# A change to a kernel

A Trainium2 kernel in Tile for eight cores. Each change is traced through the code before it is run; then its result is given, and at the end why.

## The inputs

From the reference program:

~~~python
kernel_name = 'mk_perceiver_d1_seqx_r4_1b18ce'
~~~

The reference program's inputs, by name, type and shape, before any split over the cores:

~~~text
x: bfloat16 [16, 64, 256]
ctx_1024: bfloat16 [16, 1601, 256]
L0_xattn_Wq: bfloat16 [256, 256]
L0_xattn_bq: bfloat16 [256]
L0_xattn_Wk: bfloat16 [256, 256]
L0_xattn_bk: bfloat16 [256]
L0_xattn_Wv: bfloat16 [256, 256]
L0_xattn_bv: bfloat16 [256]
L0_xattn_Wo: bfloat16 [256, 256]
L0_xattn_bo: bfloat16 [256]
L0_attn_W_in: bfloat16 [1160, 256]
L0_attn_W_conv: bfloat16 [512, 1, 4]
L0_attn_b_conv: bfloat16 [512]
L0_attn_A_log: bfloat16 [8, 64, 64]
L0_attn_D: bfloat16 [8, 64]
L0_attn_dt_bias: bfloat16 [8]
L0_attn_norm_w: bfloat16 [512]
L0_attn_W_out: bfloat16 [256, 512]
L0_ffn_Ws1: bfloat16 [256, 1024]
L0_ffn_bs1: bfloat16 [1024]
L0_ffn_Ws2: bfloat16 [512, 256]
L0_ffn_bs2: bfloat16 [256]
L0_ffn_We1: bfloat16 [12, 256, 1536]
L0_ffn_be1: bfloat16 [12, 1536]
L0_ffn_We2: bfloat16 [12, 768, 256]
L0_ffn_be2: bfloat16 [12, 256]
L0_ffn_Wr: bfloat16 [256, 12]
L0_ffn_br: bfloat16 [12]
~~~

## The kernel

This version passes the check below. Parts that the changes do not touch are left out, as marked.

~~~python
from contextlib import ExitStack
import numpy as np
import concourse.bass as bass
from concourse import mybir
F32 = mybir.dt.float32
F16 = mybir.dt.float16
BF16 = mybir.dt.bfloat16
I32 = mybir.dt.int32
AF = mybir.ActivationFunctionType
ALU = mybir.AluOpType
AX = mybir.AxisListType
ENG = mybir.EngineType
SCHED = {ENG.PE, ENG.Activation, ENG.DVE, ENG.Pool}
PSUM = bass.MemoryType.PSUM
DEBUG = None
S = 1601
SPAD = 1616
NB = 2
E = 12
NWARM = 9
KACT = ((0, 2), (1, 0), (1, 1), (1, 2))
DVEADD = ((0, 0), (0, 1), (7, 0), (12, 1), (13, 0))
NEARLY = 9
def input_shard_spec():
    ax = ("core_a", "core_b", "hbm")
    return {"x": (ax, None, None), "ctx_1024": (ax, None, None)}
KPLAN = (
# ... lines 28 to 30 left out
def _consts():
# ... lines 32 to 53 left out
    return c, h, np.tile(g, (128, 1)), tri
def kernel(tc, ins, outs):
    nc = tc.nc
    out = outs[0]
    I = {k.replace("L0_", ""): v for k, v in ins.items()}
# ... lines 59 to 63 left out
    with ExitStack() as top:
        const = top.enter_context(tc.tile_pool(name="const", bufs=1))
        small = top.enter_context(tc.tile_pool(name="small", bufs=2))
        wp = top.enter_context(tc.tile_pool(name="ffnw", bufs=1))
        mp = top.enter_context(tc.tile_pool(name="mamw", bufs=1))
        x_sb = const.tile([128, 256], BF16, name="x_sb")
        nc.sync.dma_start(out=x_sb[:], in_=I["x"].rearrange("b l d -> (b l) d"))
        wq = const.tile([128, 2, 256], BF16, name="wq")
        nc.scalar.dma_start(out=wq[:], in_=I["xattn_Wq"].rearrange("(c p) n -> p c n", p=128))
        chh = const.tile([128, 656], F16, name="chh")
        nc.scalar.dma_start(out=chh[:, 0:128], in_=ch_d[:, 0:128])
        rowsQ = const.tile([4, 128], BF16, name="rowsQ")
        nc.scalar.dma_start(out=rowsQ[0:2, :], in_=I["xattn_bq"].rearrange("(c p) -> c p", p=128))
        nc.scalar.dma_start(out=rowsQ[2:4, :], in_=I["xattn_bk"].rearrange("(c p) -> c p", p=128))
        wk = const.tile([128, 2, 256], BF16, name="wk")
        nc.scalar.dma_start(out=wk[:], in_=I["xattn_Wk"].rearrange("(c p) n -> p c n", p=128))
        cf = const.tile([128, 96], F32, name="cf")
# ... lines 81 to 91 left out
        mhalf = const.tile([128, 1], F32, name="mhalf")
        nc.gpsimd.memset(mhalf[:], -0.5)
        mhalf = mhalf[:]
        warm = const.tile([128, 512], BF16, name="warm")
        nc.gpsimd.memset(warm[:], 0.0)
        nc.scalar.activation(out=small.tile([128, 1], F32, name="tbl")[:], in_=mhalf, func=AF.Exp)
        identb = const.tile([128, 128], BF16, name="identb")
        rz = const.tile([128, 1032], BF16, name="rz")
        nc.gpsimd.memset(rz[:], 0.0)
        be2 = const.tile([128, 256], BF16, name="be2")
        wtT = const.tile([128, 128], F16, name="wtT")
        ast = mp.tile([128, 8, 128], BF16, name="ast")
        xE = mp.tile([128, 2, 7, 2, 16], F16, name="xE")
        cz = mp.tile([128, 64, 32], F16, name="cz")
        rowsA = const.tile([128, 128], BF16, name="rowsA")
        rowsB = const.tile([28, 128], BF16, name="rowsB")
        be1v = I["ffn_be1"].rearrange("e (c p) -> (e c) p", p=128)
        def load_w(name, shape, src, eng, pool=const, dtype=BF16):
            t = pool.tile(shape, dtype, name=name)
            eng.dma_start(out=t[:], in_=src)
            return t
        def row(name):
            return I[name].rearrange("(a n) -> a n", a=1)
        ctx_pool_cm = tc.tile_pool(name="ctxp", bufs=1)
        ctx_pool = ctx_pool_cm.__enter__()
        ctxT = [ctx_pool.tile([128, 2, SPAD], BF16, name=f"ctxT{b}") for b in range(NB)]
        wv = load_w("wv", [128, 2, 256], I["xattn_Wv"].rearrange("(c p) n -> p c n", p=128), nc.scalar)
        winT = mp.tile([128, 2, 1168], BF16, name="winT")
        woutT = mp.tile([128, 4, 256], BF16, name="woutT")
        def load_ctx(b):
            for s0, s1 in ((0, 512), (512, 1024), (1024, 1600)):
                nc.sync.dma_start_transpose(out=ctxT[b][:, :, s0:s1], in_=I["ctx_1024"][b, s0:s1, :])
            for c in range(2):
                nc.sync.dma_start(out=ctxT[b][:, c, 1600:1601], in_=I["ctx_1024"][b, 1600:1601, c * 128 : (c + 1) * 128].rearrange("a p -> p a"))
        load_ctx(0)
        wcr = ctx_pool.tile([128, 512, 4], BF16, name="wcr")
        nc.sync.dma_start(out=wcr[:], in_=I["attn_W_conv"].rearrange("d (a o) k -> a o d k", a=1)[:, 0].to_broadcast([128, 512, 4]))
        wcb = ctx_pool.tile([128, 4, 512], BF16, name="wcb")
# ... lines 130 to 145 left out
        wo = const.tile([128, 2, 256], BF16, name="wo")
        for c in range(2):
            nc.sync.dma_start(out=wo[64 * c : 64 * c + 64], in_=I["xattn_Wo"][128 * c : 128 * c + 128, :].rearrange("(u q) n -> q u n", u=2))
        Dbc = mp.tile([128, 512], BF16, name="Dbc")
# ... lines 150 to 153 left out
        nc.sync.dma_start(out=rowsB[0:16, :], in_=be1v[128:144, :])
        def heat(ps, n):
            for _ in range(n):
                nc.tensor.matmul(ps[:], warm[:, 0:128], warm[:], start=True, stop=True)
        def layernorm(x_ap, name, dtype=F16):
            st = small.tile([128, 6], F32, name="ln_st")
            nc.vector.bn_stats(out=st[:], in_=x_ap)
            mv = small.tile([128, 2], F32, name="ln_mv")
            nc.vector.bn_aggr(out=mv[:], in_=st[:])
            rs = small.tile([128, 1], F32, name="ln_rs")
            ve = small.tile([128, 1], F32, name="ln_ve")
            nc.vector.tensor_scalar(out=ve[:], in0=mv[:, 1:2], scalar1=1e-5, scalar2=None, op0=ALU.add)
            nc.gpsimd.tensor_tensor(out=rs[:], in0=ve[:], in1=mhalf, op=ALU.pow)
            xn = const.tile([128, 256], dtype, name=name)
            nc.vector.tensor_scalar(out=xn[:], in0=x_ap, scalar1=mv[:, 0:1], scalar2=rs[:], op0=ALU.subtract, op1=ALU.mult)
            return xn
        vecs = const.tile([128, 160], F32, name="vecs")
# ... lines 171 to 176 left out
        with ExitStack() as st:
            pre = st.enter_context(tc.tile_pool(name="preps", bufs=1, space=PSUM))
            heat(pre.tile([128, 512], F32, name="wps"), NWARM)
            qn = layernorm(x_sb[:], "qn")
            nc.vector.tensor_copy(out=identb[:], in_=ident)
            vps = pre.tile([128, 4], BF16, name="vps")
            nc.tensor.transpose(vps[:], rowsQ[:], identb[:4, :4])
            tp = pre.tile([128, 2, 128], F16, name="tp")
            for c in range(2):
                nc.tensor.transpose(tp[:, c, :], qn[:, c * 128 : (c + 1) * 128], ident)
            qnT = const.tile([128, 2, 128], F16, name="qnT")
            nc.vector.tensor_copy(out=qnT[:], in_=tp[:])
            nc.vector.tensor_copy(out=vecs[:, 156:160], in_=vps[:])
            qbd = [const.tile([128, 2, 256], F16, name=f"qbd{b}") for b in range(NB)]
            qpss = []
            for c in range(2):
                qps = pre.tile([128, 128], F32, name=f"qps{c}")
# ... lines 194 to 196 left out
            qsb = const.tile([128, 2, 128], F16, name="qsb")
            for c in range(2):
                nc.vector.tensor_copy(out=qsb[:, c, :], in_=qpss[c][:, :])
            def prep_q(b):
                for c in range(2):
                    nc.vector.scalar_tensor_tensor(
                        out=qbd[b][:, c, :].rearrange("p (h l) -> p h l", h=4),
                        in0=qsb[:, c, b * 64 : (b + 1) * 64].unsqueeze(1).to_broadcast([128, 4, 64]),
                        scalar=bq[:, c : c + 1],
                        in1=bm.unsqueeze(2).to_broadcast([128, 4, 64]),
                        op0=ALU.add,
                        op1=ALU.mult,
                    )
            prep_q(0)
        wcv = mp.tile([128, 2, 4, 512], F16, name="wcv")
        wof = mp.tile([128, 4, 256], F16, name="wof")
        Dp = mp.tile([128, 512], F16, name="Dp")
        at_e = mp.tile([128, 8, 128], F16, name="at_e")
        pm = mp.tile([128, 128], F32, name="pm")
        identf = const.tile([128, 128], F32, name="identf")
        wrf = const.tile([128, 2, E], F32, name="wrf")
        wts = const.tile([128, 16], F32, name="wts")
        def prep_conv(ci, k):
            nc.vector.tensor_tensor(
                out=wcv[:, ci, k, :].rearrange("p (g h d) -> p g h d", g=4, h=8),
                in0=winT[:, ci, 512:1024].rearrange("p (h g d) -> p g h d", h=8, g=4),
                in1=wcb[:, k].rearrange("p (g h d) -> p g h d", g=4, h=8),
                op=ALU.mult,
            )
        def prep_out(c):
            nc.gpsimd.tensor_scalar(out=wof[:, c, :], in0=woutT[:, c, :], scalar1=nw[:, c : c + 1], scalar2=1.0, op0=ALU.mult, op1=ALU.mult)
        def prep_misc():
            nc.gpsimd.tensor_scalar(
                out=Dp[:].rearrange("p (g h d) -> p h g d", g=4, h=8), in0=Dbc[:].rearrange("p (h g d) -> p h g d", h=8, g=4), scalar1=0.5, scalar2=1.0, op0=ALU.mult, op1=ALU.mult
            )
            nc.gpsimd.tensor_copy(out=wrf[:], in_=wr[:])
            nc.gpsimd.memset(wts[:], 0.0)
            nc.gpsimd.memset(wts[:, E : E + 1], 1.0)
        def prep_a():
            nc.scalar.activation(out=at_e[:], in_=ast[:], func=AF.Exp)
# ... lines 237 to 255 left out
        def load_expert(e, pool):
            we1.append(load_w(f"we1_{e}", [128, 2, 1536], I["ffn_We1"][e].rearrange("(c p) n -> p c n", p=128), nc.sync, pool))
            we2.append(load_w(f"we2_{e}", [128, 6, 256], I["ffn_We2"][e].rearrange("(c p) n -> p c n", p=128), nc.sync, pool))
# ... lines 259 to 261 left out
        flag = const.tile([128, 8], F32, name="flag")
        def prep_flag():
            nc.vector.tensor_reduce(out=flag[:, 0:1], in_=sbig[:, 0:16].rearrange("p a b -> p (a b)"), axis=AX.X, op=ALU.max)
            nc.vector.tensor_reduce(out=flag[:, 2:3], in_=sbig[:, 0:16].rearrange("p a b -> p (a b)"), axis=AX.X, op=ALU.min)
# ... lines 266 to 270 left out
        attT = const.tile([128, 2, 128], F16, name="attT")
# ... lines 272 to 278 left out
        def emit_diag(b, acc, work):
            tmp = work.tile([128, 2, 64], F32, name="dtmp")
            nc.vector.tensor_scalar(out=tmp[:], in0=acc[:, :, 0:64], scalar1=par[0], scalar2=None, op0=ALU.mult)
            nc.vector.scalar_tensor_tensor(out=attT[:, :, b * 64 : (b + 1) * 64], in0=acc[:, :, 64:128], scalar=par[1], in1=tmp[:], op0=ALU.mult, op1=ALU.add)
        def attention_shifted():
            with ExitStack() as st:
                sp = st.enter_context(tc.tile_pool(name="ssps", bufs=1, space=PSUM))
                kp = st.enter_context(tc.tile_pool(name="skps", bufs=1, space=PSUM))
                ap = st.enter_context(tc.tile_pool(name="saps", bufs=1, space=PSUM))
                work = st.enter_context(tc.tile_pool(name="swork", bufs=1))
                for b in range(NB):
                    acc = ap.tile([128, 2, 128], F32, name="sacc")
                    nc.tensor.matmul(acc[:].rearrange("p c n -> p (c n)"), warm[:, 0:128], warm[:, 0:256], start=True, stop=False, skip_group_check=True)
                    def tile(keys, r, last):
                        kps = kp.tile([128, 2, 128], F32, name="skp")
                        kt = work.tile([128, 2, 128], F16, name="skt")
                        for c in range(2):
                            for ci in range(2):
                                nc.tensor.matmul(kps[:, c, :r], wk[:, ci, c * 128 : (c + 1) * 128], ctxT[b][:, ci, keys], start=ci == 0, stop=ci == 1)
                            nc.vector.tensor_scalar(out=kt[:, c, :r], in0=kps[:, c, :r], scalar1=bk[:, c : c + 1], scalar2=None, op0=ALU.add)
                        sps = sp.tile([128, 1024], F32, name="ssp")
                        for c in range(2):
                            for u in range(2):
                                ks = slice(64 * u, 64 * u + 64)
                                o = u * 512 + c * 256
                                nc.tensor.matmul(sps[:r, o : o + 256], kt[ks, c, :r], qbd[b][ks, c, :], start=True, stop=True, tile_position=(64 * u, 0))
                        mx = work.tile([128, 16], BF16, name="smx")
                        nc.vector.tensor_reduce(out=mx[:r], in_=sps[:r, :].rearrange("p (h l) -> p h l", l=64), axis=AX.X, op=ALU.max)
                        sh = work.tile([128, 1024], F32, name="ssh")
                        nc.vector.tensor_tensor(
                            out=sh[:r].rearrange("p (h l) -> p h l", l=64),
                            in0=sps[:r].rearrange("p (h l) -> p h l", l=64),
                            in1=mx[:r].unsqueeze(2).to_broadcast([r, 16, 64]),
                            op=ALU.subtract,
                        )
                        ee = work.tile([128, 1024], BF16, name="see")
                        nc.scalar.activation(out=ee[:r], in_=sh[:r], func=AF.Exp)
                        sm = work.tile([128, 16], F32, name="ssm")
                        nc.vector.tensor_reduce(out=sm[:r], in_=ee[:r].rearrange("p (h l) -> p h l", l=64), axis=AX.X, op=ALU.add)
                        nc.vector.reciprocal(out=sm[:r], in_=sm[:r])
                        vps = kp.tile([128, 256], F32, name="svp")
                        nc.tensor.matmul(vps[:r], ones[:, :r], bv.rearrange("p (c u q) -> p u c q", c=2, u=2), start=True, stop=False)
                        for ci in range(2):
                            nc.tensor.matmul(vps[:r], ctxT[b][:, ci, keys], wv[:, ci, :].rearrange("p (c u q) -> p u c q", c=2, u=2), start=False, stop=ci == 1)
                        vv = work.tile([128, 256], BF16, name="svv")
                        nc.vector.tensor_tensor(
                            out=vv[:r].rearrange("p (h d) -> p h d", d=16),
                            in0=vps[:r].rearrange("p (h d) -> p h d", d=16),
                            in1=sm[:r].unsqueeze(2).to_broadcast([r, 16, 16]),
                            op=ALU.mult,
                        )
                        for c in range(2):
                            for j in range(4):
                                h0 = c * 8 + 2 * j
                                nc.tensor.matmul(
                                    acc[32 * j : 32 * j + 32, c, :],
                                    vv[:r, h0 * 16 : h0 * 16 + 32],
                                    ee[:r, h0 * 64 : h0 * 64 + 128],
                                    start=False,
                                    stop=last,
                                    tile_position=(0, 32 * j),
                                    skip_group_check=True,
                                )
# ... lines 342 to 345 left out
        def attention(sbig):
            with ExitStack() as st:
                sp = st.enter_context(tc.tile_pool(name="sps", bufs=2, space=PSUM))
                kp = st.enter_context(tc.tile_pool(name="kps", bufs=1, space=PSUM))
                vp = st.enter_context(tc.tile_pool(name="vps", bufs=2, space=PSUM))
                ap = st.enter_context(tc.tile_pool(name="aps", bufs=1, space=PSUM))
                work = st.enter_context(tc.tile_pool(name="awork", bufs=2))
                kts, kpss, ees, e1s, e2s, recs, vvs, accs = {}, {}, {}, {}, {}, {}, {}, {}
                def emit_kmm(b, g, c):
                    n = min(512, S - 512 * g)
                    if c == 0:
                        kts[b, g] = work.tile([128, 2, 512], F16, name="kt", bufs=3)
                    if (b, g, c) in ((0, 0, 1), (0, 1, 1)):
                        kps = vp.tile([128, 2, 256], F32, name="vps").rearrange("p t d -> p (t d)")
                    else:
                        kps = kp.tile([128, 512], F32, name="kps")
                    kpss[b, g, c] = kps
                    for ci in range(2):
                        nc.tensor.matmul(kps[:, :n], wk[:, ci, c * 128 : (c + 1) * 128], ctxT[b][:, ci, g * 512 : g * 512 + n], start=ci == 0, stop=ci == 1)
                def emit_kev(b, g, c):
                    n = min(512, S - 512 * g)
                    kt, kps = kts[b, g], kpss.pop((b, g, c))
                    if c == 0 or (b, g) in KACT:
                        nc.scalar.activation(out=kt[:, c, :n], in_=kps[:, :n], func=AF.Identity, bias=bk[:, c : c + 1])
                    else:
                        nc.vector.tensor_scalar(out=kt[:, c, :n], in0=kps[:, :n], scalar1=bk[:, c : c + 1], scalar2=None, op0=ALU.add)
                def emit_s(k, i):
                    b, g, t0, nt, r, n = steps[k]
                    if i == 0:
                        ees[k] = work.tile([128, 2, 1024], BF16, name="ee", bufs=5)
                    kt, s0 = kts[b, g], t0 + i * 128
                    sps = sp.tile([128, 1024], F32, name="sps")
# ... lines 378 to 389 left out
                def emit_add(k, i):
                    b, g, t0, nt, r, n = steps[k]
                    if i == 0:
                        e1s[k] = work.tile([128, 2, 16, 32], BF16, name="e1", bufs=3)
                    e4 = ees[k][:r, i, :].rearrange("p (h l) -> p h l", l=64)
                    eng = nc.vector if (k, i) in DVEADD else nc.gpsimd
                    eng.tensor_tensor(out=e1s[k][:r, i], in0=e4[:, :, 0:32], in1=e4[:, :, 32:64], op=ALU.add)
                def emit_v(k):
                    b, g, t0, nt, r, n = steps[k]
                    vps = vp.tile([128, 2, 256], F32, name="vps")
                    bvp = bv.rearrange("p (c u q) -> p u c q", c=2, u=2)
                    for i in range(nt):
                        s0 = g * 512 + t0 + i * 128
                        nc.tensor.matmul(vps[:r, i, :], ones[:, :r], bvp, start=True, stop=False)
                        for ci in range(2):
                            nc.tensor.matmul(vps[:r, i, :], ctxT[b][:, ci, s0 : s0 + r], wv[:, ci, :].rearrange("p (c u q) -> p u c q", c=2, u=2), start=False, stop=ci == 1)
                    return vps
                def emit_e2(k):
                    b, g, t0, nt, r, n = steps[k]
                    e2s[k] = work.tile([128, 2, 16, 16], BF16, name="e2")
                    nc.vector.tensor_tensor(out=e2s[k][:r, :nt], in0=e1s[k][:r, :nt, :, 0:16], in1=e1s[k][:r, :nt, :, 16:32], op=ALU.add)
                def sums(k):
                    b, g, t0, nt, r, n = steps[k]
                    idx = b * 13 + g * 4 + t0 // 128
                    return sbig[:r, idx : idx + nt, :]
                def emit_sum(k):
                    b, g, t0, nt, r, n = steps[k]
                    nc.vector.tensor_reduce(out=sums(k), in_=e2s[k][:r, :nt], axis=AX.X, op=ALU.add)
                def emit_rec(k):
                    b, g, t0, nt, r, n = steps[k]
                    recs[k] = work.tile([128, 2, 16], F32, name="rec")
                    nc.vector.reciprocal(out=recs[k][:r, :nt], in_=sums(k))
                def emit_vv(k, vps):
                    b, g, t0, nt, r, n = steps[k]
                    vvs[k] = work.tile([128, 2, 256], BF16, name="vv")
                    nc.vector.tensor_tensor(
                        out=vvs[k][:r, :nt].rearrange("p t (h d) -> p t h d", d=16),
                        in0=vps[:r, :nt].rearrange("p t (h d) -> p t h d", d=16),
                        in1=recs[k][:r, :nt].unsqueeze(3).to_broadcast([r, nt, 16, 16]),
                        op=ALU.mult,
                    )
                def emit_attn(k):
                    b, g, t0, nt, r, n = steps[k]
                    if b not in accs:
                        accs[b] = ap.tile([128, 2, 128], F32, name="acc")
# ... lines 435 to 459 left out
                for k in range(ns + 3):
# ... lines 461 to 484 left out
                    if k > ns:
                        heat(kp.tile([128, 512], F32, name="kps"), 5 if k == ns + 1 else 4)
# ... lines 487 to 492 left out
        sbig = const.tile([128, 26, 16], F32, name="sbig")
# ... lines 494 to 500 left out
        bad = const.tile([128, 2], F16, name="bad")
        nc.vector.scalar_tensor_tensor(out=bad[:], in0=flag[:, 2:4], scalar=1e-30, in1=flag[:, 4:6], op0=ALU.is_lt, op1=ALU.add)
        badi = const.tile([1, 1], I32, name="badi")
        with tc.tile_pool(name="flps", bufs=1, space=PSUM) as fp:
            fps = fp.tile([1, 1], F32, name="fps")
# ... lines 506 to 508 left out
            vps2 = fp.tile([128, 128], BF16, name="vps2")
            nc.tensor.transpose(vps2[:], rowsA[:], identb[:])
            nc.scalar.copy(out=vecs[:, 0:128], in_=vps2[:])
            vps3 = fp.tile([128, 28], BF16, name="vps3")
# ... lines 513 to 516 left out
            wps = fp.tile([128, 2, 8], BF16, name="wps")
# ... lines 518 to 524 left out
        x1 = const.tile([128, 256], F32, name="x1")
        with tc.tile_pool(name="x1ps", bufs=1, space=PSUM) as pp:
            ps = pp.tile([128, 256], F32, name="x1p")
# ... lines 528 to 531 left out
        def dump(t):
            o = const.tile([128, 256], BF16, name="dump")
            nc.vector.tensor_copy(out=o[:], in_=t)
            nc.sync.dma_start(out=out.rearrange("b l d -> (b l) d")[0:128, :], in_=o[:])
        if DEBUG == "x1":
            return dump(x1[:])
        x2 = const.tile([128, 256], F32, name="x2")
        man = tc.manual_schedule(engines=SCHED)
        man.__enter__()
        with ExitStack() as st:
            dram = st.enter_context(tc.tile_pool(name="dram", bufs=1, space=bass.MemoryType.DRAM))
            mw = st.enter_context(tc.tile_pool(name="mwork", bufs=1, reuse_waits="tile"))
            tw = st.enter_context(tc.tile_pool(name="twork", bufs=2, reuse_waits="tile"))
            yp = st.enter_context(tc.tile_pool(name="yps", bufs=1, space=PSUM, reuse_waits="tile"))
            yps = yp.tile([128, 512], F32, name="yps")
            zps = yp.tile([128, 512], F32, name="zps")
            sps = ExitStack()
            pp = sps.enter_context(tc.tile_pool(name="mps", bufs=1, space=PSUM, reuse_waits="tile"))
            dbp = pp.tile([128, 512], F32, name="dbp")
            dps = pp.tile([128, 8], F32, name="dps")
            nc.tensor.matmul(dps[:], ones, dtb_row, start=True, stop=False)
            xps = pp.tile([128, 512], F32, name="xps")
# ... lines 554 to 556 left out
            tp = [pp.tile([128, 128], F16, name=f"tp1{c}") for c in range(2)]
# ... lines 558 to 563 left out
            def perm(ci, k):
                return xE[:, ci, k : k + 4].rearrange("p q b j -> p (q b j)")
            for ci in range(2):
                nc.tensor.matmul(dps[:], perm(ci, 3), winT[:, ci, 1152:1160], start=False, stop=ci == 1)
            bcps = pp.tile([128, 2, 64], F32, name="bcps")
# ... lines 569 to 582 left out
            mxv = mw.tile([128, 8], F32, name="mxv")
            av = mw.tile([128, 8], F32, name="av")
            nc.vector.tensor_scalar(out=mxv[:], in0=dps[:], scalar1=0.0, scalar2=None, op0=ALU.max)
            nc.vector.scalar_tensor_tensor(out=av[:], in0=mxv[:], scalar=-2.0, in1=dps[:], op0=ALU.mult, op1=ALU.add)
            eu = mw.tile([128, 8], F32, name="eu")
            nc.scalar.activation(out=eu[:], in_=av[:], func=AF.Exp)
            lu = mw.tile([128, 8], F32, name="lu")
            nc.scalar.activation(out=lu[:], in_=eu[:], func=AF.Ln, bias=1.0)
            bt = mw.tile([128, 64], F32, name="bt")
# ... lines 592 to 596 left out
            dtk = mw.tile([128, 8], F32, name="dtk")
            nc.vector.tensor_tensor(out=dtk[:], in0=mxv[:], in1=lu[:], op=ALU.add)
            dx = mw.tile([128, 64, 8], F16, name="dx")
            dtb = mw.tile([128, 64, 8], F16, name="dtb")
# ... lines 601 to 613 left out
            th = tw.tile([128, 512], F32, name="th", tag="t")
# ... lines 615 to 617 left out
            mms = [mw.tile([128, 16, t1 - t0, 8], F16, name=f"mm{i}") for i, (t0, t1) in enumerate(spans)]
# ... lines 619 to 627 left out
            xin = mw.tile([128, 512], F16, name="xin")
            nc.vector.scalar_tensor_tensor(out=xin[:], in0=th[:], scalar=1.0, in1=xps[:], op0=ALU.add, op1=ALU.mult)
            xd = dram.tile([128, 512], F16, name="xd")
            nc.sync.dma_start(out=xd[:], in_=xin[:])
            zs = mw.tile([128, 512], F16, name="zs")
            thz = tw.tile([128, 512], F32, name="thz", tag="t")
            yd = mw.tile([128, 512], F16, name="yd")
            def late_front():
                nc.scalar.activation(out=thz[:], in_=zps[:], func=AF.Tanh, scale=0.5)
                nc.gpsimd.tensor_tensor(out=yd[:], in0=xin[:], in1=Dp[:], op=ALU.mult)
            def late_z():
                nc.vector.scalar_tensor_tensor(out=zs[:], in0=thz[:], scalar=1.0, in1=zps[:], op0=ALU.add, op1=ALU.mult)
            sps.close()
            with ExitStack() as sc:
                argp = sc.enter_context(tc.tile_pool(name="argp", bufs=6, space=PSUM, reuse_waits="tile"))
                sw = sc.enter_context(tc.tile_pool(name="swork", bufs=2, reuse_waits="tile"))
                hp = sc.enter_context(tc.tile_pool(name="hpool", bufs=2, reuse_waits="tile"))
                aas, bbs, xbs, hss = {}, {}, {}, {}
                def emit_x(j):
                    xbs[j] = sw.tile([128, 4, 512], F16, name="xb", bufs=3)
                    for b in range(2):
                        nc.sync.dma_start(
                            out=xbs[j][64 * b : 64 * b + 64],
                            in_=xd[:].rearrange("(a q k) c -> a k q c", a=1, q=4)[:, 16 * b + j].to_broadcast([64, 4, 512]),
                        )
                def emit_b(j):
                    bbs[j] = sw.tile([128, 4, 512], F16, name="bb")
                    for q in range(4):
                        nc.gpsimd.tensor_scalar(out=bbs[j][:, q, :], in0=xbs[j][:, q, :], scalar1=bt[:, 16 * q + j : 16 * q + j + 1], scalar2=1.0, op0=ALU.mult, op1=ALU.mult)
                def emit_a(j):
                    i = j if j < 2 else 2 if j < 4 else j // 4 + 2
                    m, t0 = mms[i], 4 * j - spans[i][0]
                    ars = [argp.tile([128, 512], F32, name="ar") for g in range(4)]
# ... lines 661 to 670 left out
                    aas[j] = sw.tile([128, 32, 4, 16], F16, name="a")
                    for g in range(4):
                        nc.scalar.activation(out=aas[j][:, 8 * g : 8 * g + 8].rearrange("p h t d -> p (h t d)"), in_=ars[g][:], func=AF.Exp, scale=-1.0)
                def emit_mm(i, d0, d1):
                    t0, t1 = spans[i]
                    for d in range(d0, d1):
                        nc.scalar.activation(out=mms[i][:, d], in_=dtb[:, t0:t1], func=AF.Copy, scale=dm[:, d : d + 1])
                def emit_b_pe(j):
                    bbs[j] = sw.tile([128, 4, 512], F16, name="bb")
                    pbs = [argp.tile([128, 512], F32, name="ar") for q in range(4)]
                    for q in range(4):
                        nc.tensor.matmul(pbs[q][:], sel[j][32 * q : 32 * q + 32, :], xin[32 * q : 32 * q + 32, :], start=True, stop=True, tile_position=(32 * q, 0))
                    for q in range(4):
                        sc_ = bt[:, 16 * q + j : 16 * q + j + 1]
                        if q < 2:
                            nc.vector.tensor_scalar(out=bbs[j][:, q, :], in0=pbs[q][:], scalar1=sc_, scalar2=None, op0=ALU.mult)
                        else:
                            nc.scalar.activation(out=bbs[j][:, q, :], in_=pbs[q][:], func=AF.Copy, scale=sc_)
                def emit_y(j):
                    for q in range(4):
                        nc.tensor.matmul(yps[32 * q : 32 * q + 32, :], cz[:, 4 * j + q, :], hss.pop(4 * j + q), start=j == 0, stop=j == 15, tile_position=(0, 32 * q), skip_group_check=True)
# ... lines 692 to 696 left out
                for j in range(16):
# ... lines 698 to 706 left out
                    for q in range(4):
# ... lines 708 to 710 left out
                        else:
                            m = hp.tile([128, 2, 256], F16, name="m")
                            hn = hp.tile([128, 2, 256], F16, name="hn", bufs=9)
# ... lines 714 to 732 left out
                heat(argp.tile([128, 512], F32, name="ar"), 4)
                emit_y(15)
            hps = st.enter_context(tc.tile_pool(name="hps", bufs=1, space=PSUM, reuse_waits="tile"))
            hot = hps.tile([128, 512], F32, name="hot")
            heat(hot, 2)
            yg = mw.tile([128, 512], F16, name="yg")
# ... lines 739 to 745 left out
            sq = tw.tile([128, 512], F32, name="sq", tag="t")
            ssq = mw.tile([128, 1], F32, name="ssq")
            nc.scalar.activation(out=sq[:], in_=yg[:], func=AF.Square, accum_out=ssq[:])
            rv = mw.tile([128, 2], F32, name="rv")
            nc.vector.tensor_scalar(out=rv[:, 0:1], in0=ssq[:], scalar1=1.0 / 512, scalar2=4e-6, op0=ALU.mult, op1=ALU.add)
            nc.gpsimd.tensor_tensor(out=rv[:, 1:2], in0=rv[:, 0:1], in1=mhalf, op=ALU.pow)
            with tc.tile_pool(name="ops", bufs=1, space=PSUM, reuse_waits="tile") as pp2:
                ygT = mw.tile([128, 4, 128], F16, name="ygT")
                rps = pp2.tile([128, 1], F32, name="rps")
                tp2 = [pp2.tile([128, 2, 128], F16, name=f"tp2{i}") for i in range(2)]
# ... lines 756 to 762 left out
                nc.scalar.activation(out=small.tile([128, 1], F32, name="tbl")[:], in_=mhalf, func=AF.Gelu)
                ops = pp2.tile([128, 256], F32, name="ops")
# ... lines 765 to 769 left out
                rn = mw.tile([128, 1], F32, name="rn")
# ... lines 771 to 775 left out
        mine = const.tile([128, 256], BF16, name="mine")
        fin = top.enter_context(tc.tile_pool(name="fin", bufs=1))
        every = fin.tile([128, 8, 256], BF16, name="every")
        cc = None if DEBUG else top.enter_context(tc.collective(replica_groups=[list(range(8))], shared_outs=[every[:]], sems=2))
        with ExitStack() as st:
            fw = st.enter_context(tc.tile_pool(name="fwork", bufs=1, reuse_waits="tile"))
            gw = st.enter_context(tc.tile_pool(name="gwork", bufs=3, reuse_waits="tile"))
            cg = load_w("cg", [128, 176], cg_d[:, :], nc.sync, fw, F32)
            tri = load_w("tri", [128, 128], tri_d[:, :], nc.sync, fw, F16)
            for e in range(NEARLY, E):
                load_expert(e, fw)
            man = st.enter_context(tc.manual_schedule(engines=SCHED))
            ms = st.enter_context(tc.tile_pool(name="ms", bufs=1, space=PSUM, reuse_waits="tile"))
            pas = st.enter_context(tc.tile_pool(name="pas", bufs=2, space=PSUM, reuse_waits="tile"))
            pgs = st.enter_context(tc.tile_pool(name="pgs", bufs=2, space=PSUM, reuse_waits="tile"))
            pys = st.enter_context(tc.tile_pool(name="pys", bufs=2, space=PSUM, reuse_waits="tile"))
            accp = st.enter_context(tc.tile_pool(name="accp", bufs=1, space=PSUM, reuse_waits="tile"))
            acc = accp.tile([128, 256], F32, name="facc")
            G = fw.tile([128, 16, 64], F16, name="G")
            nc.gpsimd.memset(G[:, 15], 0.0)
            wth = fw.tile([128, 16], F16, name="wth")
            nc.gpsimd.memset(wth[:], 0.0)
            xnf = layernorm(x2[:], "xn2", F32)
            xnh = fw.tile([128, 256], F16, name="xnh")
            nc.scalar.copy(out=xnh[:], in_=xnf[:])
            x2T = fw.tile([128, 2, 128], F32, name="x2T")
            x2h = fw.tile([128, 2, 128], F16, name="x2h")
            tp = ms.tile([128, 2, 128], F32, name="ms")
# ... lines 804 to 807 left out
            lp = pys.tile([128, 256], F32, name="py")
            for c in range(2):
                nc.tensor.matmul(lp[:, 0:E], x2T[:, c, :], wrf[:, c, :], start=c == 0, stop=c == 1)
            lg = fw.tile([128, E], F32, name="lg")
            nc.vector.tensor_tensor(out=lg[:], in0=lp[:, 0:E], in1=brb[:], op=ALU.add)
            m8 = fw.tile([128, 8], F32, name="m8")
            nc.vector.max(out=m8[:], in_=lg[:])
            selh = fw.tile([128, E], F16, name="selh")
            nc.vector.tensor_scalar(out=selh[:], in0=lg[:], scalar1=m8[:, 1:2], scalar2=None, op0=ALU.is_ge)
            dl = fw.tile([128, 4], F32, name="dl")
            nc.vector.tensor_tensor(out=dl[:, 0:1], in0=m8[:, 1:2], in1=m8[:, 0:1], op=ALU.subtract)
            nc.scalar.activation(out=dl[:, 1:2], in_=dl[:, 0:1], func=AF.Tanh, scale=0.5 / 1.5)
            def shared(c0, half=2, nch=4):
                pg = pgs.tile([128, 384], F32, name="pg")
                pa = pas.tile([128, 384], F32, name="pa")
                for p, off in ((pg, nch), (pa, 0)):
                    for c in range(half):
                        for ci in range(2):
                            col = (off + c0 + c) * 128
                            nc.tensor.matmul(p[:, c * 128 : c * 128 + 128], ws1[:, ci, col : col + 128], x2h[:, ci, :], start=ci == 0, stop=ci == 1)
                return pg, pa
            def shared_act(pg, pa, c0, half=2, nch=4):
                gl = gw.tile([128, 384], BF16, name="gl")
                act = fw.tile([128, 256], BF16, name=f"sact{c0}")
                for c in range(half):
                    sl = slice(c * 128, c * 128 + 128)
                    nc.scalar.activation(out=gl[:, sl], in_=pg[:, sl], func=AF.Gelu, bias=bs1[:, nch + c0 + c : nch + c0 + c + 1])
                for c in range(half):
                    sl = slice(c * 128, c * 128 + 128)
                    nc.vector.scalar_tensor_tensor(out=act[:, sl], in0=pa[:, sl], scalar=bs1[:, c0 + c : c0 + c + 1], in1=gl[:, sl], op0=ALU.add, op1=ALU.mult)
                return act
            sh0 = shared(0)
            rk = ms.tile([128, 2, 128], F32, name="ms")
            nc.tensor.matmul(rk[:, 0, 0:E], tri[:], selh[:], start=True, stop=False, skip_group_check=True)
            nc.tensor.matmul(rk[:, 1, 0:E], ones, selh[:], start=False, stop=True, skip_group_check=True)
            posk = fw.tile([128, E], F32, name="posk")
            nc.vector.scalar_tensor_tensor(out=posk[:], in0=selh[:], scalar=-1024.0, in1=rk[:, 0, 0:E], op0=ALU.mult, op1=ALU.add)
            ov = fw.tile([128, E], F32, name="ov")
            nc.vector.tensor_scalar(out=ov[:], in0=rk[:, 1, 0:E], scalar1=64.5, scalar2=None, op0=ALU.is_gt)
            def slots(e0, e1):
                n = e1 - e0
                nc.vector.tensor_tensor(
                    out=G[:, e0:e1],
                    in0=cg[:, 0:64].unsqueeze(1).to_broadcast([128, n, 64]),
                    in1=posk[:, e0:e1].unsqueeze(2).to_broadcast([128, n, 64]),
                    op=ALU.is_equal,
                )
            xgs = {}
            def gather(k, eng):
                xp = pys.tile([128, 2, 256], F32, name="py")
                for ci in range(2):
                    nc.tensor.matmul(xp[:, ci], xnh[:, ci * 128 : (ci + 1) * 128], G[:, 4 * k : 4 * k + 4].rearrange("p e s -> p (e s)"), start=True, stop=True)
                xgs[k] = fw.tile([128, 2, 256], F16, name=f"xg{k}")
                eng(out=xgs[k][:], in_=xp[:])
            slots(0, 4)
            gather(0, nc.scalar.copy)
            slots(4, 8)
            act0 = shared_act(*sh0, 0)
            sh1 = shared(2)
            inc = fw.tile([128, E], F32, name="inc")
            nc.vector.tensor_tensor_scan(out=inc[:], data0=cg[:, 128 : 128 + E], data1=ov[:], initial=0.0, op0=ALU.mult, op1=ALU.add)
            nc.vector.tensor_tensor(out=inc[:], in0=inc[:], in1=ov[:], op=ALU.mult)
            oh = fw.tile([128, 3, E], F32, name="oh")
            nc.vector.tensor_tensor(out=oh[:], in0=inc[:].unsqueeze(1).to_broadcast([128, 3, E]), in1=cg[:, 128:164].rearrange("p (o e) -> p o e", e=E), op=ALU.is_equal)
            ored = fw.tile([128, 3, 4], F32, name="ored")
            def pick(v, i):
                t = fw.tile([128, 3, E], F32, name=f"pk{i}")
                nc.vector.tensor_tensor(out=t[:], in0=oh[:], in1=v.unsqueeze(1).to_broadcast([128, 3, E]), op=ALU.mult)
                nc.vector.tensor_reduce(out=ored[:, :, i], in_=t[:], axis=AX.X, op=ALU.add)
            pick(cg[:, 164:176], 0)
            eo = fw.tile([1, 3], I32, name="eo")
            nc.vector.tensor_copy(out=eo[:], in_=ored[0:1, :, 0])
            def load_overflow(o):
                r = nc.sync.value_load(eo[0:1, o : o + 1], min_val=0, max_val=E - 1)
                nc.sync.dma_start(out=we1[o][:], in_=I["ffn_We1"][bass.ds(r, 1)].rearrange("a (c p) n -> p (a c) n", p=128))
                nc.sync.dma_start(out=we2[o][:], in_=I["ffn_We2"][bass.ds(r, 1)].rearrange("a (c p) n -> p (a c) n", p=128))
                we1.append(we1[o])
                we2.append(we2[o])
            act1 = shared_act(*sh1, 2)
            gather(1, nc.scalar.copy)
            nc.vector.tensor_scalar(out=dl[:, 2:3], in0=dl[:, 1:2], scalar1=0.5, scalar2=0.5, op0=ALU.mult, op1=ALU.add)
            nc.vector.tensor_scalar(out=dl[:, 3:4], in0=dl[:, 1:2], scalar1=-0.5, scalar2=0.5, op0=ALU.mult, op1=ALU.add)
            def hidden(k):
                bias = vecs[:, k * 12 : k * 12 + 12] if k < E else bo12[:, k - E]
                x = xgs[k // 4][:, :, (k % 4) * 64 : (k % 4) * 64 + 64]
                pg = pgs.tile([128, 384], F32, name="pg")
                pa = pas.tile([128, 384], F32, name="pa")
                for p, off in ((pg, 6), (pa, 0)):
                    for c in range(6):
                        for ci in range(2):
                            col = (off + c) * 128
                            nc.tensor.matmul(p[:, c * 64 : c * 64 + 64], we1[k][:, ci, col : col + 128], x[:, ci], start=ci == 0, stop=ci == 1)
                tg = gw.tile([128, 6, 64], F32, name="tg", bufs=2)
                nc.vector.tensor_tensor(out=tg[:], in0=pg[:].rearrange("p (c s) -> p c s", s=64), in1=bias[:, 6:12].unsqueeze(2).to_broadcast([128, 6, 64]), op=ALU.add)
                gl = gw.tile([128, 384], BF16, name="gl")
                nc.scalar.activation(out=gl[:], in_=tg[:].rearrange("p c s -> p (c s)"), func=AF.Gelu)
                ta = gw.tile([128, 6, 64], BF16, name="ta", bufs=3)
                nc.vector.tensor_tensor(out=ta[:], in0=pa[:].rearrange("p (c s) -> p c s", s=64), in1=bias[:, 0:6].unsqueeze(2).to_broadcast([128, 6, 64]), op=ALU.add)
                act = gw.tile([128, 384], BF16, name="act", bufs=6)
                nc.gpsimd.tensor_tensor(out=act[:], in0=ta[:].rearrange("p c s -> p (c s)"), in1=gl[:], op=ALU.mult)
                return act
            def project(p, acts):
                py = pys.tile([128, 256], F32, name="py")
                n = 64 * len(acts)
                for c in range(6):
                    for u, act in enumerate(acts):
                        nc.tensor.matmul(
                            py[64 * u : 64 * u + 64, :], act[:, c * 64 : c * 64 + 64], we2[2 * p + u][:, c, :],
                            start=c == 0, stop=c == 5, tile_position=(0, 64 * u), skip_group_check=True,
                        )
                y = gw.tile([128, 256], F16, name="y")
                nc.vector.tensor_scalar(out=y[:n], in0=py[:n], scalar1=wsl[:n, p : p + 1], scalar2=None, op0=ALU.mult)
                return p, n, y
            def scatter(p, n, y):
                nc.tensor.matmul(acc[:], sc[p // 4][:n, p % 4, :], y[:n], start=False, stop=p == 7, skip_group_check=True)
            acts = {0: hidden(0)}
            slots(8, 12)
            pick(posk[:], 1)
            for o in range(3):
                nc.vector.tensor_scalar(out=G[:, E + o], in0=cg[:, 64:128], scalar1=ored[:, o, 1:2], scalar2=None, op0=ALU.is_equal)
            acts[1] = hidden(1)
            k1 = fw.tile([128, E], F32, name="k1")
            nc.vector.tensor_scalar(out=k1[:], in0=lg[:], scalar1=m8[:, 0:1], scalar2=dl[:, 3:4], op0=ALU.is_equal, op1=ALU.mult)
            k2 = fw.tile([128, E], F32, name="k2")
            nc.vector.tensor_scalar(out=k2[:], in0=lg[:], scalar1=m8[:, 1:2], scalar2=dl[:, 2:3], op0=ALU.is_equal, op1=ALU.mult)
            nc.vector.tensor_tensor(out=wts[:, 0:E], in0=k1[:], in1=k2[:], op=ALU.add)
            pick(wts[:, 0:E], 2)
            nc.vector.tensor_copy(out=wth[:, 0:E], in_=wts[:, 0:E])
            nc.vector.tensor_copy(out=wth[:, E : E + 3], in_=ored[:, :, 2])
            acts[2] = hidden(2)
            wtp = ms.tile([128, 2, 128], F32, name="ms")
            nc.tensor.transpose(wtp[0:16, 0, :], wts[:], identf[:])
            nc.vector.tensor_copy(out=wtT[0:16, :], in_=wtp[0:16, 0, :])
            acts[3] = hidden(3)
            sc = {}
            wsl = fw.tile([128, 8], F32, name="wsl")
            wps = ms.tile([128, 2, 128], F32, name="ms")
# ... lines 945 to 947 left out
            for u in range(2):
                nc.vector.tensor_copy(out=wsl[64 * u : 64 * u + 64], in_=wv2[64 * u : 64 * u + 64, :, u])
            def turn(i):
                tps = pys.tile([128, 4, 128], F32, name="py")
                for q in range(4):
                    nc.tensor.matmul(tps[:, q], G[:, 8 * i + 2 * q : 8 * i + 2 * q + 2].rearrange("p e s -> p (e s)"), ident, start=True, stop=True)
                sc[i] = fw.tile([128, 4, 128], F16, name=f"sc{i}")
                nc.scalar.copy(out=sc[i][:], in_=tps[:])
            bo12 = fw.tile([128, 3, E], F32, name="bo12")
            def overflow_bias(o):
                t = fw.tile([128, 12, E], F32, name=f"bt{o}")
                nc.gpsimd.tensor_tensor(out=t[:], in0=vecs[:, 0:144].rearrange("p (e c) -> p c e", c=12), in1=oh[:, o].unsqueeze(1).to_broadcast([128, 12, E]), op=ALU.mult)
                nc.vector.tensor_reduce(out=bo12[:, o], in_=t[:], axis=AX.X, op=ALU.add)
            ys = {}
            for p in range(1, 8):
                if p > 1:
                    acts[2 * p] = hidden(2 * p)
                    if p < 7:
                        acts[2 * p + 1] = hidden(2 * p + 1)
                ys[p - 1] = project(p - 1, [acts[2 * p - 2], acts[2 * p - 1]])
                for o in ((0, 1), (2,))[p - 1] if p < 3 else ():
                    load_overflow(o)
                if p == 1:
                    nc.tensor.matmul(acc[:], wtT[:], be2[:], start=True, stop=False, skip_group_check=True)
                    for c in range(4):
                        nc.tensor.matmul(acc[:], (act0, act1)[c // 2][:, (c % 2) * 128 : (c % 2) * 128 + 128], ws2[:, c, :], start=False, stop=False, skip_group_check=True)
                if p == 2:
                    turn(0)
                    gather(2, nc.scalar.copy)
                if p == 3:
                    turn(1)
                    gather(3, nc.scalar.copy)
                if 2 <= p < 5:
                    overflow_bias(p - 2)
                if p > 1:
                    scatter(*ys[p - 2])
            ys[7] = project(7, [acts[14]])
            scatter(*ys[6])
            scatter(*ys[7])
            nc.vector.tensor_tensor(out=mine[:], in0=acc[:], in1=x2[:], op=ALU.add)
        if DEBUG == "out":
            return dump(mine[:])
# ... lines 990 to 996 left out
~~~

## The check

Each version is built for the chip and then run in the instruction-level simulator with its race detector on. The run must end, and the outputs must be finite and agree with the reference within bounds. A version can fail by a data race, a semaphore race, a deadlock, NaN or inf, wrong values, a read of memory that it has not written, or a refusal by the build. The simulator fills memory that was never written with NaN and refuses most reads of bytes that still belong to an earlier tile. Tile gives a tile its slot at its first write; tiles of one tag take their slots in the order in which the code first writes them, while other ready work may be reordered; a deadlock over slots is found when the kernel is built.

## Change 1, to the kernel above

~~~diff
--- before.py
+++ after.py
@@ -844,9 +844,9 @@
             nc.vector.scalar_tensor_tensor(out=posk[:], in0=selh[:], scalar=-1024.0, in1=rk[:, 0, 0:E], op0=ALU.mult, op1=ALU.add)
             ov = fw.tile([128, E], F32, name="ov")
             nc.vector.tensor_scalar(out=ov[:], in0=rk[:, 1, 0:E], scalar1=64.5, scalar2=None, op0=ALU.is_gt)
-            def slots(e0, e1):
+            def slots(e0, e1, eng):
                 n = e1 - e0
-                nc.vector.tensor_tensor(
+                eng.tensor_tensor(
                     out=G[:, e0:e1],
                     in0=cg[:, 0:64].unsqueeze(1).to_broadcast([128, n, 64]),
                     in1=posk[:, e0:e1].unsqueeze(2).to_broadcast([128, n, 64]),
@@ -859,34 +859,39 @@
                     nc.tensor.matmul(xp[:, ci], xnh[:, ci * 128 : (ci + 1) * 128], G[:, 4 * k : 4 * k + 4].rearrange("p e s -> p (e s)"), start=True, stop=True)
                 xgs[k] = fw.tile([128, 2, 256], F16, name=f"xg{k}")
                 eng(out=xgs[k][:], in_=xp[:])
-            slots(0, 4)
+            slots(0, 4, nc.vector)
+            slots(4, 8, nc.gpsimd)
+            slots(8, 12, nc.gpsimd)
+            act0 = shared_act(*sh0, 0)
+            hot = ms.tile([128, 512], F32, name="ms")
+            heat(hot, 2)
             gather(0, nc.scalar.copy)
-            slots(4, 8)
-            act0 = shared_act(*sh0, 0)
             sh1 = shared(2)
             inc = fw.tile([128, E], F32, name="inc")
             nc.vector.tensor_tensor_scan(out=inc[:], data0=cg[:, 128 : 128 + E], data1=ov[:], initial=0.0, op0=ALU.mult, op1=ALU.add)
+            act1 = shared_act(*sh1, 2)
             nc.vector.tensor_tensor(out=inc[:], in0=inc[:], in1=ov[:], op=ALU.mult)
+            nc.vector.tensor_scalar(out=dl[:, 2:3], in0=dl[:, 1:2], scalar1=0.5, scalar2=0.5, op0=ALU.mult, op1=ALU.add)
+            nc.vector.tensor_scalar(out=dl[:, 3:4], in0=dl[:, 1:2], scalar1=-0.5, scalar2=0.5, op0=ALU.mult, op1=ALU.add)
             oh = fw.tile([128, 3, E], F32, name="oh")
             nc.vector.tensor_tensor(out=oh[:], in0=inc[:].unsqueeze(1).to_broadcast([128, 3, E]), in1=cg[:, 128:164].rearrange("p (o e) -> p o e", e=E), op=ALU.is_equal)
             ored = fw.tile([128, 3, 4], F32, name="ored")
+            pks = fw.tile([128, 3, 4, E], F32, name="pks")
             def pick(v, i):
-                t = fw.tile([128, 3, E], F32, name=f"pk{i}")
-                nc.vector.tensor_tensor(out=t[:], in0=oh[:], in1=v.unsqueeze(1).to_broadcast([128, 3, E]), op=ALU.mult)
-                nc.vector.tensor_reduce(out=ored[:, :, i], in_=t[:], axis=AX.X, op=ALU.add)
-            pick(cg[:, 164:176], 0)
-            eo = fw.tile([1, 3], I32, name="eo")
-            nc.vector.tensor_copy(out=eo[:], in_=ored[0:1, :, 0])
+                nc.vector.tensor_tensor(out=pks[:, :, i], in0=oh[:], in1=v.unsqueeze(1).to_broadcast([128, 3, E]), op=ALU.mult)
+            def picked(i, n=1):
+                nc.vector.tensor_reduce(out=ored[:, :, i : i + n], in_=pks[:, :, i : i + n], axis=AX.X, op=ALU.add)
+            bo12 = fw.tile([128, 3, E], F32, name="bo12")
+            bts = fw.tile([128, 3, 12, E], F32, name="bts")
+            for o in range(3):
+                nc.gpsimd.tensor_tensor(out=bts[:, o], in0=vecs[:, 0:144].rearrange("p (e c) -> p c e", c=12), in1=oh[:, o].unsqueeze(1).to_broadcast([128, 12, E]), op=ALU.mult)
+            gather(1, nc.scalar.copy)
             def load_overflow(o):
                 r = nc.sync.value_load(eo[0:1, o : o + 1], min_val=0, max_val=E - 1)
                 nc.sync.dma_start(out=we1[o][:], in_=I["ffn_We1"][bass.ds(r, 1)].rearrange("a (c p) n -> p (a c) n", p=128))
                 nc.sync.dma_start(out=we2[o][:], in_=I["ffn_We2"][bass.ds(r, 1)].rearrange("a (c p) n -> p (a c) n", p=128))
                 we1.append(we1[o])
                 we2.append(we2[o])
-            act1 = shared_act(*sh1, 2)
-            gather(1, nc.scalar.copy)
-            nc.vector.tensor_scalar(out=dl[:, 2:3], in0=dl[:, 1:2], scalar1=0.5, scalar2=0.5, op0=ALU.mult, op1=ALU.add)
-            nc.vector.tensor_scalar(out=dl[:, 3:4], in0=dl[:, 1:2], scalar1=-0.5, scalar2=0.5, op0=ALU.mult, op1=ALU.add)
             def hidden(k):
                 bias = vecs[:, k * 12 : k * 12 + 12] if k < E else bo12[:, k - E]
                 x = xgs[k // 4][:, :, (k % 4) * 64 : (k % 4) * 64 + 64]
@@ -904,7 +909,8 @@
                 ta = gw.tile([128, 6, 64], BF16, name="ta", bufs=3)
                 nc.vector.tensor_tensor(out=ta[:], in0=pa[:].rearrange("p (c s) -> p c s", s=64), in1=bias[:, 0:6].unsqueeze(2).to_broadcast([128, 6, 64]), op=ALU.add)
                 act = gw.tile([128, 384], BF16, name="act", bufs=6)
-                nc.gpsimd.tensor_tensor(out=act[:], in0=ta[:].rearrange("p c s -> p (c s)"), in1=gl[:], op=ALU.mult)
+                eng = nc.vector if k == 14 else nc.gpsimd
+                eng.tensor_tensor(out=act[:], in0=ta[:].rearrange("p c s -> p (c s)"), in1=gl[:], op=ALU.mult)
                 return act
             def project(p, acts):
                 py = pys.tile([128, 256], F32, name="py")
@@ -916,23 +922,29 @@
                             start=c == 0, stop=c == 5, tile_position=(0, 64 * u), skip_group_check=True,
                         )
                 y = gw.tile([128, 256], F16, name="y")
-                nc.vector.tensor_scalar(out=y[:n], in0=py[:n], scalar1=wsl[:n, p : p + 1], scalar2=None, op0=ALU.mult)
+                nc.scalar.activation(out=y[:n], in_=py[:n], func=AF.Copy, scale=wsl[:n, p : p + 1])
                 return p, n, y
             def scatter(p, n, y):
                 nc.tensor.matmul(acc[:], sc[p // 4][:n, p % 4, :], y[:n], start=False, stop=p == 7, skip_group_check=True)
             acts = {0: hidden(0)}
-            slots(8, 12)
+            pick(cg[:, 164:176], 0)
             pick(posk[:], 1)
-            for o in range(3):
-                nc.vector.tensor_scalar(out=G[:, E + o], in0=cg[:, 64:128], scalar1=ored[:, o, 1:2], scalar2=None, op0=ALU.is_equal)
-            acts[1] = hidden(1)
             k1 = fw.tile([128, E], F32, name="k1")
             nc.vector.tensor_scalar(out=k1[:], in0=lg[:], scalar1=m8[:, 0:1], scalar2=dl[:, 3:4], op0=ALU.is_equal, op1=ALU.mult)
             k2 = fw.tile([128, E], F32, name="k2")
             nc.vector.tensor_scalar(out=k2[:], in0=lg[:], scalar1=m8[:, 1:2], scalar2=dl[:, 2:3], op0=ALU.is_equal, op1=ALU.mult)
+            picked(0, 2)
             nc.vector.tensor_tensor(out=wts[:, 0:E], in0=k1[:], in1=k2[:], op=ALU.add)
+            eo = fw.tile([1, 3], I32, name="eo")
+            nc.vector.tensor_copy(out=eo[:], in_=ored[0:1, :, 0])
+            acts[1] = hidden(1)
+            for o in range(3):
+                nc.vector.tensor_scalar(out=G[:, E + o], in0=cg[:, 64:128], scalar1=ored[:, o, 1:2], scalar2=None, op0=ALU.is_equal)
             pick(wts[:, 0:E], 2)
             nc.vector.tensor_copy(out=wth[:, 0:E], in_=wts[:, 0:E])
+            picked(2)
+            for o in range(3):
+                nc.vector.tensor_reduce(out=bo12[:, o], in_=bts[:, o], axis=AX.X, op=ALU.add)
             nc.vector.tensor_copy(out=wth[:, E : E + 3], in_=ored[:, :, 2])
             acts[2] = hidden(2)
             wtp = ms.tile([128, 2, 128], F32, name="ms")
@@ -953,11 +965,6 @@
                     nc.tensor.matmul(tps[:, q], G[:, 8 * i + 2 * q : 8 * i + 2 * q + 2].rearrange("p e s -> p (e s)"), ident, start=True, stop=True)
                 sc[i] = fw.tile([128, 4, 128], F16, name=f"sc{i}")
                 nc.scalar.copy(out=sc[i][:], in_=tps[:])
-            bo12 = fw.tile([128, 3, E], F32, name="bo12")
-            def overflow_bias(o):
-                t = fw.tile([128, 12, E], F32, name=f"bt{o}")
-                nc.gpsimd.tensor_tensor(out=t[:], in0=vecs[:, 0:144].rearrange("p (e c) -> p c e", c=12), in1=oh[:, o].unsqueeze(1).to_broadcast([128, 12, E]), op=ALU.mult)
-                nc.vector.tensor_reduce(out=bo12[:, o], in_=t[:], axis=AX.X, op=ALU.add)
             ys = {}
             for p in range(1, 8):
                 if p > 1:
@@ -977,8 +984,6 @@
                 if p == 3:
                     turn(1)
                     gather(3, nc.scalar.copy)
-                if 2 <= p < 5:
-                    overflow_bias(p - 2)
                 if p > 1:
                     scatter(*ys[p - 2])
             ys[7] = project(7, [acts[14]])
~~~

### Trace

1. Hunks in order.
 - `slots` takes an engine argument and writes `G[:, e0:e1]` on it.
 - `slots(0, 4)` stays on Vector. `slots(4, 8)` and `slots(8, 12)` go to GpSimd, ahead of `act0`.
 - A new `hot` tile [128, 512] F32, tag `ms`, gets two warm matmuls before `gather(0)`.
 - `act1` and the `dl` columns 2 and 3 move up.
 - `pk0..2` become `pks` [128, 3, 4, 12], and reduction is split off as `picked`. `bt0..2` become `bts` and move up with `bo12`.
 - `eo` is now written after `hidden(0)`. `gather(1)` follows the `bts` products.
 - The `act` product for k = 14 goes to Vector.
 - The evacuation in `project` goes to ScalarE.
 - `pick`, `picked`, k1/k2, the `G[:, E + o]` writes and the `bo12` reductions are reordered. `overflow_bias` and its calls go.

2. Legality of `slots` on GpSimd. Inputs are `cg` and `posk`, output is `G`, all from the SBUF pool `fw`; none is PSUM, which the Trainium skill's PSUM page forbids to GpSimd. `posk` is SBUF even though it was computed from `rk`. With n = 4, both inputs broadcast to [128, 4, 64] and `G[:, 4:8]` is [128, 4, 64]. The operation is `is_equal`; GpSimd already runs `tensor_tensor` with pow, add and mult, and with step-0 broadcasts in the bias product. The Trainium skill does not list which comparisons GpSimd takes, so a small doubt remains. Each result is 0 or 1, exact in F16.

3. Who writes each G column before a read? Columns 0:4 come from Vector, 4:12 from GpSimd, 12:15 from the `G[:, E + o]` loop, and 15 from the memset. `gather(0)` reads 0:4, `gather(1)` 4:8, `gather(2)` 8:12, `gather(3)` 12:16. `turn(0)` reads 0:8 and `turn(1)` 8:16, both from p = 2 on. Every writer precedes its readers in the code, and Tile tracks the tile accesses. The two GpSimd calls write disjoint columns, and neither reads the other's output, so the warning about Q7 cores running ahead of each other has nothing to act on. Closed.

4. PSUM size. `hot` is 512 × 4 = 2048 bytes, exactly one bank; the other `ms` tiles take 1024 bytes, padded to a bank. The banks are ms 1, pas 2, pgs 2, pys 2 and accp 1, 8 in all as before. The heat output of 512 F32 fits one bank. Space closes.

5. Can the single `ms` slot lock up, given `manual_schedule` keeps four engines in order? The order is `tp`, `rk`, `hot`, `wtp`, `wps`. `hot` needs `rk` released. Its readers are `posk` and `ov`, both on Vector before `slots(0, 4)`, and they wait only on the `rk` matmuls, which precede heat on TensorE. `hot` has no reader; `wtp` comes later on TensorE itself. Does the heat's `start=True` damage a live group? `rk` is finished and read, and `hot` has the bank alone. No lock and no overwrite.

6. Front order, in full.
 - TensorE: sh0, rk, heat, gather 0, sh1, gather 1, hidden 0.
 - ScalarE: tanh, Gelu of act0, copy of xg0, Gelu of act1, copy of xg1, Gelu of hidden 0.
 - Vector: posk, ov, slots 0:4, act0, scan, act1, inc product, dl, oh, then hidden 0.
 - GpSimd: slots 4:8, slots 8:12, three `bts` products, act of hidden 0.

 Does any head wait on something behind it? act1 on Vector needs Gelu act1, which needs sh1 on TensorE and the xg0 copy; that copy needs gather 0, which needs slots 0:4, earlier on Vector. The `bts` products need `oh`, which follows act1 and needs nothing from GpSimd. gather 1 needs slots 4:8, first on GpSimd after `posk`. No cycle.

7. pgs and pas slots. sh0 takes slot 0, sh1 slot 1, hidden 0 slot 0 after act0's readers, hidden 1 slot 1 after act1's. act0 and act1 both precede hidden 0 on Vector and ScalarE. In pys, `lp` takes slot 0, xp0 slot 1, xp1 slot 0 after `lg`, and py of project 0 slot 1 after the xg0 copy. Closed.

8. `pks` and `ored`. `pick` writes `pks[:, :, i]`, [128, 3, 12], matching `oh`. `picked(0, 2)` reduces [128, 3, 2, 12] to `ored[:, :, 0:2]`, [128, 3, 2]. Indices 0 and 1 are both written just before it. `picked(2)` reduces [128, 3, 1, 12] to [128, 3, 1] after `pick(wts[:, 0:E], 2)`. Is plane 3 ever read? The only ranges are 0:2 and 2:3, so the unwritten plane stays unread. `ored` column 0 feeds `eo`, column 1 feeds `G[:, E + o]`, column 2 feeds `wth`; each read follows its reduction.

9. `wts`. k1 reads `dl[:, 3:4]` and k2 `dl[:, 2:3]`, both written before `oh`. The add into `wts[:, 0:E]` precedes pick 2, and `wtp` transposes `wts` after hidden 2. Values are as before.

10. Moved names. `load_overflow` closes over `eo`, now assigned later in the same function; the first call is in the loop at p = 1, after the assignment. `hidden` closes over `bo12`, which is reduced before `acts[2]`, while its first read is `hidden(12)` at p = 6. Each reduction takes `bts[:, o]`, [128, 12, 12], to [128, 12] in the same p-c-e layout as the old `t`. `vecs[:, 0:144]` was filled before this section for the hidden biases (part of its fill is left out). Space: before padding, `pks` takes 576 bytes against 432, `bts` 1728 against 3 × 576 = 1728; growth 144 bytes before padding, small.

11. `project` on ScalarE: `activation` Copy from `py[:n]` with `scale=wsl[:n, p : p + 1]`, the form `emit_b_pe` uses with `sc_`. For p = 7, n = 64 and both start at partition 0. The F16 output goes to SBUF. `wsl` is copied before the p loop. The arithmetic is still a product, and no bias is added.

12. Does that move lock pys or ScalarE? At p = 1, py0 is read by y0, behind the Gelus of hidden 0 to 3. At p = 2, the Gelus of hidden 4 and 5 come, then y1, the sc0 copy, the xg2 copy; TensorE runs hidden 4 and 5, project 1, turn 0 (slot of py0, freed by y0), gather 2 (slot of py1, freed by y1), scatter 0. At p = 7 it runs hidden 14 and project 6, then project 7, with y7 in the slot of y4, freed by scatter 4 at p = 6. Each wait points backwards.

13. k = 14 on Vector: `ta` comes from Vector, `gl` from ScalarE, whose `tg` is earlier on Vector. The `act` slot was k = 8's, freed by project 4 at p = 5. Inputs and output are SBUF. Closed.

14. `load_overflow` keeps its place: experts 0 and 1 are reloaded after project 0, expert 2 after project 1, so the old weights' readers are already traced.

15. Weighing. No fault was followed to a failure. The riskiest new access is the heat write into the one-slot `ms` tag between `rk` and `wtp`, closed by `posk` and `ov` standing before `slots(0, 4)` on Vector. The remaining doubt is `is_equal` on GpSimd. The forecast is a pass.

Verdict before the run: it passes the check (chance of passing: 87 in 100).

### Result

The version was refused by the build.

~~~text
AssertionError: tensor_tensor on nc.gpsimd: is_equal with in0 dt.float32, in1 dt.float32 and out dt.float16 has no Pool-engine datapath: with a floating-point out the Pool engine runs only pow, or add, subtract and mult on floating-point inputs (neuron-cc: NCC_IBIR766 "the Pool engine only supports pow/add/subtract/mult for float TensorTensor", or NCC_IXCG966 / NCC_IXCG083 when in0 is a 32- or 64-bit integer); use nc.vector.tensor_tensor
~~~

## Trying a fix

The build refuses a `tensor_tensor` on `nc.gpsimd` whose operation is `is_equal`, with in0 and in1 float32 and out float16. With a floating-point output that engine runs only pow, or add, subtract and mult on floating-point inputs. The call is in `slots`: `cg` is in0 (F32), `posk` in1 (F32), `G` the output (F16). The change set it off by passing `nc.gpsimd` in `slots(4, 8, nc.gpsimd)` and `slots(8, 12, nc.gpsimd)`; step 2 of the trace left this as a doubt. A repair can run the comparison on Vector, as the message asks. Only these two arguments need to change, and both must, since mending one leaves the same refusal. Their new early place stays. The other printed GpSimd `tensor_tensor` calls use pow, add or mult.

~~~diff
--- before.py
+++ after.py
@@ -861,6 +861,6 @@
                 eng(out=xgs[k][:], in_=xp[:])
             slots(0, 4, nc.vector)
-            slots(4, 8, nc.gpsimd)
-            slots(8, 12, nc.gpsimd)
+            slots(4, 8, nc.vector)
+            slots(8, 12, nc.vector)
             act0 = shared_act(*sh0, 0)
             hot = ms.tile([128, 512], F32, name="ms")
~~~

All three `slots` calls now compare on Vector, as the passing version did. They need only `cg` and `posk`, both ready before them, so `act0` merely stands behind two more comparisons and no wait points forward. `gather(1)` and `gather(2)` still follow their writers. Tiles and space are unchanged. The remaining risk is a second fault that the refusal hid, in the `hot` tile, the batched `pks` reductions or the ScalarE evacuation; the trace closes each, so a pass is likely. Chance of passing: 90 in 100.

The patched version passed the check.

The run confirms that the patched version builds and passes the check; it was not run on a chip. That cures the fault. It gives up the change's move of two `slots` calls to GpSimd: all three compares now stand on Vector ahead of `act0`. The `eng` parameter stays, always `nc.vector`. That mending one call alone would be refused again was not run.

## Why change 1 failed

The rule comes from the build's message: the Pool engine takes a `tensor_tensor` by its operation and dtypes, and a compare with a floating-point out is outside what it runs. No slot, semaphore or order of events enters into it.

Before the change `nc.vector.tensor_tensor` was written inside `slots`, so no caller could place the compare elsewhere. The `eng` argument removed that protection.

On a chip. The build refuses this version, so no program exists and nothing reaches a chip.

The trace in hindsight. Step 2 visited the fault and let it go. It noted that "GpSimd already runs `tensor_tensor` with pow, add and mult" and read that as support for a compare, which those three operations are not. The step recorded the output as F16 and doubted comparisons in general, but did not ask whether Pool has this one for those types. It called the doubt "small", and step 15 ranked the heat write as the riskier point and carried the doubt into a pass.

The printed code gave a hint: every printed `is_equal`, `is_ge`, `is_gt` and `is_lt` before the change is on Vector, and every printed `tensor_tensor` on GpSimd is pow, add or mult. That is suggestive, not proof; the engine's operation list decides it. Step 3 counted writers of `G` and took the two Pool calls as legal. The recounts in steps 4, 7, 8 and 10 hold, and the patched version, which keeps the heat write, passed.

To carry over. When a change moves a `tensor_tensor` to GpSimd, check the operation together with the three dtypes against what Pool runs: with a floating-point out, only pow, or add, subtract and mult on floating-point inputs, so a `tensor_tensor` compare with such an output stays on Vector.
